# Bag-of-indices presence vectors through a two-layer fp32 network

A Trainium2 kernel in raw Bass, and a series of changes to it. Each change is traced through the code, then its result is given.

For each tile of 128 rows the kernel turns index lists into presence vectors over the vocabulary and applies two linear layers with biases. The vector engine packs one-hot words into two halves of `onehot`, the tensor engine counts them in PSUM, and the scalar engine takes the sign of the counts into `hits`. With `KT` at 40 and `D` at 256 the first-layer weights arrive as 10 chunks of four k tiles through four stages (`NWCH` is 10, `GROUPS` is 6), and each weight is kept in `w1_parts` as a high and a low float32r part. The scalar engine makes every high part; the low parts of chunks 0 to 4 come from tensor engine sums that the scalar engine copies, those of chunks 5 to 9 from `split_low` on the vector engine. Counting semaphores such as `w_high`, `low_ready`, `onehot_ready`, `counted` and `hit_ready` order the engines, each value standing for a chunk, a tile or a group.

## The inputs

The reference program's inputs, by name, type and shape:

~~~text
r_x: int32 [2048, 100]
L0_rec_W1: float32 [256, 5000]
L0_rec_b1: float32 [256]
L0_rec_W2: float32 [625, 256]
L0_rec_b2: float32 [625]
~~~

## The kernel

This version passes the check below.

~~~python
import concourse.bass as bass
from concourse import mybir
from contextlib import ExitStack
def bag_mlp_kernel(nc: bass.Bass, x_t: bass.AP, w1_t: bass.AP, b1: bass.AP, w2_t: bass.AP, b2: bass.AP,
                   out: bass.AP):
    fp32, f32r = mybir.dt.float32, mybir.dt.float32r
    i32, fp8 = mybir.dt.int32, mybir.dt.float8e4
    ALU = mybir.AluOpType
    ACT = mybir.ActivationFunctionType
    P = 128
    M, ROWS = x_t.shape
    N, D = w1_t.shape
    C = w2_t.shape[1]
    NT = ROWS // P
    KT = -(-N // P)
    TAIL = N - (KT - 1) * P
    DC = D // P
    DROPPED = N
    ONE_BITS = 0x42600000
    STEP_BITS = 0x0C000000
    LO_WORDS = P // 4
    HI_WORDS = KT // 4
    WORDS = LO_WORDS + HI_WORDS
    BANK = 512
    BR = BANK // KT
    GR = 2 * BR
    GROUPS = -(-P // GR)
    CUTS = [0, 10, 18, 26, 34, KT]
    WCH = 4
    NWCH = KT // WCH
    STAGES = 4
    PE_CH = 5
    CS = [0, (C + 1) // 2, C]
    HT_COL = 320
    ctx = ExitStack()
    with ctx:
        def sb(name, shape, dt):
            return ctx.enter_context(nc.sbuf_tensor(name, shape, dt))
        def sem(name):
            return ctx.enter_context(nc.semaphore(name))
        w1_parts = sb("w1_parts", [P, KT, 2, D], f32r)
        w1_stage = sb("w1_stage", [P, STAGES, WCH, D], fp32)
        hits = sb("hits", [P, 2, KT, P], f32r)
        onehot = sb("onehot", [P, 2, P, WORDS], i32)
        x_sb = sb("x_sb", [P, ROWS], i32)
        x_wrap = sb("x_wrap", [P, 2 * P], i32)
        lo_key = sb("lo_key", [P, 2 * P], i32)
        hi_key = sb("hi_key", [P, 2 * P], i32)
        lo_bits = sb("lo_bits", [P, 2 * P], i32)
        hi_bits = sb("hi_bits", [P, 2 * P], i32)
        w2_sb = sb("w2_sb", [P, DC, C], fp32)
        b1_sb = sb("b1_sb", [P, DC], fp32)
        b2_sb = sb("b2_sb", [P, C], fp32)
        ident = sb("ident", [P, P], fp32)
        ident_neg = sb("ident_neg", [P, P], f32r)
        h_high = sb("h_high", [P, D], fp32)
        h_sb = sb("h_sb", [P, D], fp32)
        ht_sb = sb("ht_sb", [P, DC, P], fp32)
        y_sb = sb("y_sb", [P, 2, C], fp32)
        counts = ctx.enter_context(nc.psum_tensor("counts", [P, 2, 2, BANK], fp32))
        h_ps = ctx.enter_context(nc.psum_tensor("h_ps", [P, 2, BANK], fp32))
        y_ps = ctx.enter_context(nc.psum_tensor("y_ps", [P, 2, BANK], fp32))
        x_landed = [sem("x_first_landed"), sem("x_rest_landed")]
        w_landed = [sem(f"w_landed{s}") for s in range(STAGES)]
        tail_zeroed = sem("tail_zeroed")
        small_landed = sem("small_landed")
        ident_made = sem("ident_made")
        w_high = sem("w_high")
        neg_made = sem("neg_made")
        low_summed = sem("low_summed")
        low_copied = sem("low_copied")
        low_ready = sem("low_ready")
        prep = sem("prep")
        onehot_ready = sem("onehot_ready")
        counted = sem("counted")
        hit_ready = sem("hit_ready")
        first_done = sem("first_done")
        high_copied = sem("high_copied")
        h_ready = sem("h_ready")
        ht_done = sem("ht_done")
        ht_ready = sem("ht_ready")
        y_done = sem("y_done")
        y_ready = sem("y_ready")
        stored = [sem("stored0"), sem("stored1")]
        onehot8 = onehot[:, :, :, :].bitcast(fp8)
        block = ctx.enter_context(nc.Block())
        @block.sync
        def _(sp):
            sp.dma_start(x_sb[0:M, 0:2 * P], x_t[:, 0:2 * P]).then_inc(x_landed[0], 16)
            for c in range(NWCH):
                s = c % STAGES
                if STAGES <= c < STAGES + PE_CH:
                    sp.wait_ge(low_summed, c - STAGES + 1)
                elif c >= STAGES + PE_CH:
                    sp.wait_ge(low_ready, c - STAGES - PE_CH + 1)
                k0 = c * WCH
                full = WCH if c < NWCH - 1 else WCH - 1
                src = w1_t[k0 * P:(k0 + full) * P, :].rearrange("(k p) d -> p k d", p=P)
                sp.dma_start(w1_stage[:, s, 0:full, :], src).then_inc(w_landed[s], 16)
                if c == NWCH - 1:
                    sp.wait_ge(tail_zeroed, 1)
                    sp.dma_start(w1_stage[0:TAIL, s, full, :], w1_t[(KT - 1) * P:N, :]).then_inc(w_landed[s], 16)
                if c == STAGES - 1:
                    sp.dma_start(x_sb[0:M, 2 * P:ROWS], x_t[:, 2 * P:ROWS]).then_inc(x_landed[1], 16)
                if c == NWCH - 3:
                    sp.dma_start(w2_sb[:, :, :], w2_t.rearrange("(c p) n -> p c n", p=P)).then_inc(small_landed, 16)
                    sp.dma_start(b1_sb[:, :], b1).then_inc(small_landed, 16)
                    sp.dma_start(b2_sb[:, :], b2.rearrange("(a n) -> a n", a=1).broadcast_to([P, C])).then_inc(small_landed, 16)
            with sp.Fori(0, NT // 2) as i:
                for s in range(2):
                    sp.wait_ge(y_ready, 2 * i + s + 1)
                    sp.dma_start(out[bass.ds((2 * i + s) * P, P), :], y_sb[:, s, :]).then_inc(stored[s], 16)
            for s in range(2):
                sp.wait_ge(stored[s], 16 * (NT // 2))
        @block.gpsimd
        def _(pool):
            nc.gpsimd.memset(ident[:, :], 0.0).then_inc(ident_made, 1)
            pool.wait_ge(ident_made, 1)
            nc.gpsimd.affine_select(out=ident[:, :], in_=ident[:, :], compare_op=ALU.not_equal, fill=1.0,
                                    base=0, pattern=[[-1, P]], channel_multiplier=1).then_inc(ident_made, 1)
            pool.wait_ge(low_ready, NWCH - STAGES - PE_CH)
            nc.gpsimd.memset(w1_stage[:, (NWCH - 1) % STAGES, WCH - 1, :], 0.0).then_inc(tail_zeroed, 1)
        def w_arrived(eng, c):
            eng.wait_ge(w_landed[c % STAGES], 16 * (c // STAGES + 1 + (c == NWCH - 1)))
        def low_ps(c):
            return y_ps[:, :, :] if c % 2 == 0 else counts[:, 1, :, :]
        @block.scalar
        def _(act):
            def split_high(c):
                w_arrived(act, c)
                nc.scalar.activation(w1_parts[:, c * WCH:(c + 1) * WCH, 0, :], w1_stage[:, c % STAGES, :, :],
                                     ACT.Copy).then_inc(w_high, 1)
            def copy_low(c):
                act.wait_ge(low_summed, c + 1)
                nc.scalar.activation(w1_parts[:, c * WCH:(c + 1) * WCH, 1, :].rearrange("p (b a) d -> p b a d", b=2),
                                     low_ps(c).rearrange("p b (a d) -> p b a d", d=D), ACT.Copy).then_inc(low_copied, 1)
            def make_hits(t, par, g):
                act.wait_ge(counted, t * GROUPS + g + 1)
                rows = min(GR, P - g * GR)
                if rows == GR:
                    src = counts[:, g % 2, :, 0:BR * KT].rearrange("p b (r k) -> p k b r", k=KT)
                    dst = hits[:, par, :, g * GR:(g + 1) * GR].rearrange("p k (b r) -> p k b r", b=2)
                else:
                    src = counts[:, g % 2, 0, 0:rows * KT].rearrange("p (r k) -> p k r", k=KT)
                    dst = hits[:, par, :, g * GR:P]
                nc.scalar.activation(dst, src, ACT.Sign).then_inc(hit_ready, 1)
            def copy_high(t, par):
                act.wait_ge(first_done, t + 1)
                act.wait_ge(h_ready, t)
                nc.scalar.activation(h_high[:, :], h_ps[:, par, 0:D], ACT.Copy).then_inc(high_copied, 1)
            def add_b1(t):
                act.wait_ge(ht_done, t + 1)
                for c in range(DC):
                    nc.scalar.activation(ht_sb[:, c, :], y_ps[:, c, HT_COL:HT_COL + P], ACT.Identity,
                                         bias=b1_sb[:, c:c + 1]).then_inc(ht_ready, 1)
            def tile(t, par):
                copy_high(t - 1, 1 - par)
                add_b1(t - 1)
                for g in range(GROUPS):
                    make_hits(t + 1, 1 - par, g)
            act.wait_ge(ident_made, 2)
            nc.scalar.activation(ident_neg[:, :], ident[:, :], ACT.Copy, scale=-1.0).then_inc(neg_made, 1)
            split_high(0)
            for c in range(1, NWCH - 1):
                split_high(c)
                if c - 1 < PE_CH:
                    copy_low(c - 1)
            for g in range(GROUPS):
                make_hits(0, 0, g)
            split_high(NWCH - 1)
            for g in range(GROUPS):
                make_hits(1, 1, g)
            act.wait_ge(small_landed, 48)
            with act.Fori(0, (NT - 2) // 2) as i:
                tile(2 * i + 1, 1)
                tile(2 * i + 2, 0)
            for t in range(NT - 2, NT):
                copy_high(t, t % 2)
                add_b1(t)
        @block.vector
        def _(dve):
            steps = 9
            def keys(pair):
                n = [0]
                def step(ins):
                    n[0] += 1
                    ins.then_inc(prep, 1)
                def sofar():
                    dve.wait_ge(prep, steps * pair + n[0])
                x = x_sb[0:M, bass.ds(pair * 2 * P, 2 * P)]
                step(nc.vector.tensor_scalar(x, x, -8192.0, 8191.0, ALU.max, ALU.min))
                sofar()
                step(nc.vector.tensor_scalar(x_wrap[0:M, :], x, 0.0, float(DROPPED + 1), ALU.is_lt, ALU.mult))
                sofar()
                step(nc.vector.scalar_tensor_tensor(x, x, 0.0, x_wrap[0:M, :], ALU.add, ALU.add))
                sofar()
                step(nc.vector.tensor_scalar(lo_bits[0:M, :], x, 26, STEP_BITS,
                                             ALU.logical_shift_left, ALU.bitwise_and))
                step(nc.vector.tensor_scalar(hi_bits[0:M, :], x, 19, STEP_BITS,
                                             ALU.logical_shift_left, ALU.bitwise_and))
                step(nc.vector.tensor_scalar(lo_key[0:M, :], x, P - 4, None, ALU.bitwise_and))
                step(nc.vector.tensor_scalar(hi_key[0:M, :], x, -4 * P, None, ALU.bitwise_and))
                sofar()
                step(nc.vector.tensor_scalar(lo_bits[0:M, :], lo_bits[0:M, :], ONE_BITS, None, ALU.bitwise_or))
                step(nc.vector.tensor_scalar(hi_bits[0:M, :], hi_bits[0:M, :], ONE_BITS, None, ALU.bitwise_or))
                sofar()
                assert n[0] == steps
            def encode(par, before=None, tiles=1):
                if before is not None:
                    dve.wait_ge(counted, before)
                half = slice(par * P, (par + tiles) * P)
                words = onehot[0:M, par:par + tiles, :, :].rearrange("p s r w -> p (s r) w")
                for w in range(WORDS):
                    lo = w < LO_WORDS
                    key, bits = (lo_key, lo_bits) if lo else (hi_key, hi_bits)
                    value = 4 * w if lo else 4 * P * (w - LO_WORDS)
                    last = nc.vector.scalar_tensor_tensor(words[:, :, w], key[0:M, half], float(value),
                                                          bits[0:M, half].bitcast(fp32), ALU.is_equal, ALU.mult)
                last.then_inc(onehot_ready, tiles)
            def split_low(c):
                w_arrived(dve, c)
                dve.wait_ge(w_high, c + 1)
                nc.vector.tensor_tensor(w1_parts[:, c * WCH:(c + 1) * WCH, 1, :], w1_stage[:, c % STAGES, :, :],
                                        w1_parts[:, c * WCH:(c + 1) * WCH, 0, :].bitcast(fp32),
                                        ALU.subtract).then_inc(low_ready, 1)
            def add_parts(t, par):
                dve.wait_ge(high_copied, t + 1)
                dve.wait_ge(ht_done, t)
                nc.vector.tensor_tensor(h_sb[:, :], h_ps[:, par, D:2 * D], h_high[:, :], ALU.add).then_inc(h_ready, 1)
            def add_b2(t, par, stores=None):
                if stores is not None:
                    dve.wait_ge(stored[par], stores)
                for c in range(2):
                    dve.wait_ge(y_done, 2 * t + c + 1)
                    last = nc.vector.tensor_tensor(y_sb[:, par, CS[c]:CS[c + 1]], y_ps[:, c, 0:CS[c + 1] - CS[c]],
                                                   b2_sb[:, CS[c]:CS[c + 1]], ALU.add)
                last.then_inc(y_ready, 1)
            dve.wait_ge(x_landed[0], 16)
            keys(0)
            encode(0, tiles=2)
            for c in range(PE_CH, NWCH - 1):
                split_low(c)
            dve.wait_ge(x_landed[1], 16)
            keys(1)
            split_low(NWCH - 1)
            encode(0, before=2 * GROUPS, tiles=2)
            dve.wait_ge(small_landed, 48)
            for t in range(2):
                add_parts(t, t)
                if t == 1:
                    keys(2)
                    encode(0, before=3 * GROUPS)
                add_b2(t, t)
            with dve.Fori(1, (NT - 4) // 2) as i:
                add_parts(2 * i, 0)
                encode(1, before=(2 * i + 2) * GROUPS)
                add_b2(2 * i, 0, stores=16 * i)
                add_parts(2 * i + 1, 1)
                keys(i + 2)
                encode(0, before=(2 * i + 3) * GROUPS)
                add_b2(2 * i + 1, 1, stores=16 * i)
            for t in range(NT - 4, NT):
                add_parts(t, t % 2)
                if t == NT - 4:
                    encode(1, before=(t + 2) * GROUPS)
                add_b2(t, t % 2, stores=16 * (t // 2))
        @block.tensor
        def _(pe):
            def count(par, g):
                for r in range(min(GR, P - g * GR)):
                    row = g * GR + r
                    at = r % BR * KT
                    last = nc.tensor.matmul(counts[:, g % 2, r // BR, at:at + KT], onehot8[0:M, par, row, 0:P],
                                            onehot8[0:M, par, row, P:P + KT], start=True, stop=True)
                last.then_inc(counted, 1)
            def counts_read(t, g):
                if g >= 2:
                    pe.wait_ge(hit_ready, t * GROUPS + g - 1)
            def first_layer(par, k0, k1):
                for k in range(k0, k1):
                    last = nc.tensor.matmul(h_ps[:, par, :], hits[:, par, k, :],
                                            w1_parts[:, k, :, :].rearrange("p a d -> p (a d)"),
                                            start=(k == 0), stop=(k == KT - 1))
                if k1 == KT:
                    last.then_inc(first_done, 1)
            def transposes(t):
                pe.wait_ge(h_ready, t + 1)
                if not isinstance(t, int) or t > 0:
                    pe.wait_ge(y_ready, t)
                for c in range(DC):
                    last = nc.tensor.transpose(y_ps[:, c, HT_COL:HT_COL + P], h_sb[:, c * P:(c + 1) * P], ident[:, :])
                last.then_inc(ht_done, 1)
            def second_layer(t, b):
                if b == 0:
                    pe.wait_ge(ht_ready, DC * (t + 1))
                for c in range(DC):
                    last = nc.tensor.matmul(y_ps[:, b, 0:CS[b + 1] - CS[b]], ht_sb[:, c, :],
                                            w2_sb[:, c, CS[b]:CS[b + 1]], start=(c == 0), stop=(c == DC - 1))
                last.then_inc(y_done, 1)
            def tile(t, par):
                pe.wait_ge(hit_ready, (t + 1) * GROUPS)
                pe.wait_ge(h_ready, t - 1)
                first_layer(par, CUTS[0], CUTS[1] - 1)
                pe.wait_ge(onehot_ready, t + 2)
                first_layer(par, CUTS[1] - 1, CUTS[1])
                transposes(t - 1)
                count(1 - par, 0)
                for g in range(1, GROUPS - 1):
                    counts_read(t + 1, g)
                    first_layer(par, CUTS[g], CUTS[g + 1])
                    count(1 - par, g)
                counts_read(t + 1, GROUPS - 1)
                second_layer(t - 1, 0)
                count(1 - par, GROUPS - 1)
                second_layer(t - 1, 1)
            pe.wait_ge(ident_made, 2)
            for c in range(PE_CH):
                w_arrived(pe, c)
                if c >= 2:
                    pe.wait_ge(low_copied, c - 1)
                k0, s, half = c * WCH, c % STAGES, WCH // 2
                for b in range(2):
                    nc.tensor.matmul(low_ps(c)[:, b, :], ident[:, :],
                                     w1_stage[:, s, b * half:(b + 1) * half, :].rearrange("p a d -> p (a d)"),
                                     start=True, stop=False)
                if c == 0:
                    pe.wait_ge(neg_made, 1)
                pe.wait_ge(w_high, c + 1)
                for b in range(2):
                    last = nc.tensor.matmul(low_ps(c)[:, b, :], ident_neg[:, :],
                                            w1_parts[:, k0 + b * half:k0 + (b + 1) * half, 0, :], start=False, stop=True)
                last.then_inc(low_summed, 1)
            pe.wait_ge(onehot_ready, 1)
            pe.wait_ge(low_copied, PE_CH)
            for g in range(GROUPS):
                counts_read(0, g)
                count(0, g)
            pe.wait_ge(hit_ready, GROUPS)
            for c in range(NWCH):
                if c >= PE_CH:
                    pe.wait_ge(low_ready, c - PE_CH + 1)
                first_layer(0, c * WCH, (c + 1) * WCH)
                if 1 <= c < GROUPS + 1:
                    counts_read(1, c - 1)
                    count(1, c - 1)
            with pe.Fori(0, (NT - 2) // 2) as i:
                tile(2 * i + 1, 1)
                tile(2 * i + 2, 0)
            t = NT - 1
            pe.wait_ge(hit_ready, NT * GROUPS)
            pe.wait_ge(h_ready, t - 1)
            first_layer(t % 2, 0, CUTS[1])
            transposes(t - 1)
            first_layer(t % 2, CUTS[1], CUTS[2])
            second_layer(t - 1, 0)
            second_layer(t - 1, 1)
            first_layer(t % 2, CUTS[2], KT)
            transposes(t)
            second_layer(t, 0)
            second_layer(t, 1)
def kernel(r_x, L0_rec_W1, L0_rec_b1, L0_rec_W2, L0_rec_b2):
    import numpy as np
    import concourse.bacc as bacc
    from concourse import mybir as mb
    from concourse.bass_utils import run_bass_kernel_spmd
    arrays = {
        "x_t": np.ascontiguousarray(np.asarray(r_x).T),
        "w1_t": np.ascontiguousarray(np.asarray(L0_rec_W1).T),
        "b1": np.ascontiguousarray(np.asarray(L0_rec_b1).reshape(-1, 128).T),
        "w2_t": np.ascontiguousarray(np.asarray(L0_rec_W2).T),
        "b2": np.ascontiguousarray(L0_rec_b2),
    }
    rows, width = arrays["x_t"].shape[1], arrays["w2_t"].shape[1]
    nc = bacc.Bacc("TRN2", target_bir_lowering=False, num_devices=1)
    args = [nc.dram_tensor(name, a.shape, mb.dt.from_np(a.dtype), kind="ExternalInput").ap()
            for name, a in arrays.items()]
    out = nc.dram_tensor("y", (rows, width), mb.dt.float32, kind="ExternalOutput").ap()
    bag_mlp_kernel(nc, *args, out)
    return run_bass_kernel_spmd(nc, [arrays], core_ids=[0]).results[0]["y"]
~~~

## The check

Each version is built for the chip and then run in the instruction-level simulator with its race detector on. The run must end, and the outputs must be finite and agree with the reference within bounds. A version can fail by a data race (a PSUM bank conflict among them), a semaphore race, a deadlock, NaN or inf, wrong values, a read of memory that it has not written, or a refusal by the build. The simulator fills memory that was never written with NaN and refuses most reads of bytes that still belong to an earlier tile.

## Change 1, to the kernel above

~~~diff
--- before.py
+++ after.py
@@ -29,6 +29,7 @@
     WCH = 4
     NWCH = KT // WCH
     STAGES = 4
+    LATE = NWCH - 2
     PE_CH = 5
     CS = [0, (C + 1) // 2, C]
     HT_COL = 320
@@ -242,8 +243,9 @@
                 split_low(c)
             dve.wait_ge(x_landed[1], 16)
             keys(1)
-            split_low(NWCH - 1)
-            encode(0, before=2 * GROUPS, tiles=2)
+            for c in range(LATE, NWCH):
+                split_low(c)
+            encode(0, before=GROUPS)
             dve.wait_ge(small_landed, 48)
             for t in range(2):
                 add_parts(t, t)
~~~

The change makes the vector engine run `split_low` from `LATE` to the last chunk after `keys(1)`, and makes the next `encode` write one tile, waiting on `counted` at `GROUPS`. Two things are to be checked: whether each value of `low_ready` still stands for the chunk its waiters expect, and whether every tile's one-hot words reach `onehot` before `count` reads them.

The first vector loop, `for c in range(PE_CH, NWCH - 1):`, splits chunks 5 to 8 and leaves `low_ready` at 4. The new loop starts at `LATE`, which is 8, so `split_low(8)` runs again and raises 5, and `split_low(9)` raises 6. The tensor engine waits for 4 before chunk 8 and 5 before chunk 9.

At 4 it may start `first_layer` on k 32 to 35 and read both parts from `w1_parts`. The repeated `split_low(8)` writes those low parts behind waits on `x_landed[1]`, `prep`, `w_landed[0]` and `w_high`, which those matmuls do not raise. Read and rewrite are unordered, a data race on `w1_parts`. The rewrite stores the same bytes, but 5 also releases chunk 9 before `split_low(9)`, which could harm a chip. Both engines reach chunk 8 before chunk 9, so the race comes first.

`encode(0, before=GROUPS)` writes half 0 alone, so half 1 of `onehot` still holds tile 1's words when tile 3 is counted. That count lies beyond tile 0's first layer.

Verdict: it fails with a data race.

Result: the version failed with a data race.

~~~text
RaceCondition: Single-core race (core 0)
READ(w1_parts) without proper synchronization with prior op WRITE(w1_parts) which is DVE instruction #65, but this READ is only synchronized with DVE instructions through #55.
Prior Instruction I-353 : DVE TensorTensor wait:S[w_high]>=9 out=[dt.float32r@w1_parts_set+16640:[[20480, 128], [512, 4], [1, 256]]] in=[dt.float32@w1_stage_set:[[4096, 128], [1, 1024]], dt.float32@w1_parts_set+16384:[[20480, 128], [512, 4], [1, 256]]] op=AluOpType.subtract  update:S[low_ready]++1
Current Instruction I-1058 :  PE Matmult wait:S[low_ready]>=4 out=[dt.float32@h_ps_set:[[1024, 128], [1, 512]]] in=[dt.float32r@w1_parts_set+16384:[[20480, 128], [1, 512]], dt.float32r@hits_set+4096:[[10240, 128], [1, 128]]] start_tensor_calc=False stop_tensor_calc=False tile_size=(128, 128) tile_position=(0, 0) 
~~~

## Change 2, to the kernel above

~~~diff
--- before.py
+++ after.py
@@ -29,6 +29,7 @@
     WCH = 4
     NWCH = KT // WCH
     STAGES = 4
+    LATE = NWCH - 2
     PE_CH = 5
     CS = [0, (C + 1) // 2, C]
     HT_COL = 320
@@ -161,13 +162,14 @@
             act.wait_ge(ident_made, 2)
             nc.scalar.activation(ident_neg[:, :], ident[:, :], ACT.Copy, scale=-1.0).then_inc(neg_made, 1)
             split_high(0)
-            for c in range(1, NWCH - 1):
+            for c in range(1, LATE):
                 split_high(c)
                 if c - 1 < PE_CH:
                     copy_low(c - 1)
             for g in range(GROUPS):
                 make_hits(0, 0, g)
-            split_high(NWCH - 1)
+            for c in range(LATE, NWCH):
+                split_high(c)
             for g in range(GROUPS):
                 make_hits(1, 1, g)
             act.wait_ge(small_landed, 48)
@@ -238,18 +240,19 @@
             dve.wait_ge(x_landed[0], 16)
             keys(0)
             encode(0, tiles=2)
-            for c in range(PE_CH, NWCH - 1):
+            for c in range(PE_CH, LATE):
                 split_low(c)
             dve.wait_ge(x_landed[1], 16)
             keys(1)
-            split_low(NWCH - 1)
-            encode(0, before=2 * GROUPS, tiles=2)
+            for c in range(LATE, NWCH):
+                split_low(c)
+            encode(0, before=GROUPS)
             dve.wait_ge(small_landed, 48)
             for t in range(2):
                 add_parts(t, t)
                 if t == 1:
                     keys(2)
-                    encode(0, before=3 * GROUPS)
+                encode(1 - t, before=(t + 2) * GROUPS)
                 add_b2(t, t)
             with dve.Fori(1, (NT - 4) // 2) as i:
                 add_parts(2 * i, 0)
~~~

The change moves `split_high` and `split_low` of the second-to-last chunk later and encodes the third and fourth tiles in separate calls, the fourth after `add_parts(0, 0)`. Two things are to be checked: whether the scalar, vector and tensor engines' waits for the late chunks form no cycle, and whether each `encode` finds its tile's keys intact and its half of `onehot` already counted.

The scalar engine runs `split_high` 0 to 7, then `make_hits(0, 0, g)` on `counted` 1 to 6. The tensor engine posts those after `onehot_ready` at 1 and `low_copied` at 5, ahead of its first `low_ready` wait. `split_high(8)` needs a chunk loaded after `low_summed` at 5. `split_high(9)` needs one loaded after `low_ready` at 1, given by `split_low(5)` in the first vector loop. The next six counts need `low_ready` up to 2 and hits that the scalar engine makes after `split_high(9)`. `split_low(8)` and `split_low(9)` find `w_high` at 9 and 10 and raise 4 and 5, the values for chunks 8 and 9. No wait leads back.

`keys(1)` makes keys for tiles 2 and 3. `keys(2)` stands behind both encodes in the vector queue, strict FIFO by the Trainium skill's page "PSUM — Partial Sum Buffer". Its writes to the keys also wait for `prep` from its own first three steps, queued behind those encodes. Half 0 is rewritten after `counted` 6, half 1 after 12, half 0 again after 18: tiles 0, 1 and 2 are counted. `onehot_ready` steps 2, 3, 4, 5, matching `t + 2`.

Verdict: it passes the check.

Result: the version passed the check.

## Change 3, on top of change 2

~~~diff
--- before.py
+++ after.py
@@ -162,7 +162,7 @@
             act.wait_ge(ident_made, 2)
             nc.scalar.activation(ident_neg[:, :], ident[:, :], ACT.Copy, scale=-1.0).then_inc(neg_made, 1)
             split_high(0)
-            for c in range(1, LATE):
+            for c in range(1, NWCH - 1):
                 split_high(c)
                 if c - 1 < PE_CH:
                     copy_low(c - 1)
~~~

The change extends the scalar engine's first chunk loop to `NWCH - 1`, while the later loop still starts at `LATE`. Two things are to be checked: whether each value of `w_high` still means that the chunk its waiters expect is in `w1_parts`, and whether every write of a high part in `w1_parts` is ordered against that part's readers on the vector and tensor engines.

The first scalar loop now covers chunks 1 to 8, and its `split_high(8)` raises `w_high` to 9. The later loop, `for c in range(LATE, NWCH):`, runs `split_high(8)` again for 10 and `split_high(9)` for 11. `split_low(c)` waits for `c + 1`, so `split_low(9)` is released at 10 by the repeat, ahead of `split_high(9)`.

`split_low(8)` is released at 9 by the first `split_high(8)` and reads chunk 8's high part from `w1_parts`. The repeat writes that same part. It waits for `w_landed[0]`, behind `make_hits(0, 0, g)` and so behind `counted` at 6. Those counts wait for `onehot_ready`, which the vector engine raises in `encode(0, tiles=2)`, ahead of every `split_low`. Nothing in that chain covers the read by `split_low(8)`.

The read and the write are unordered, a data race on `w1_parts`. The repeat stores the same bytes, but the early `split_low(9)` could harm a chip. The race is met first: the repeat is what raises `w_high` to 10, and `split_low(8)` precedes `split_low(9)`.

Verdict: it fails with a data race.

Result: the version failed with a data race.

~~~text
RaceCondition: Single-core race (core 0)
WRITE(w1_parts) without proper synchronization with prior op READ(w1_parts) which is DVE instruction #64, but this WRITE is only synchronized with DVE instructions through #51.
Prior Instruction I-352 : DVE TensorTensor wait:S[w_high]>=9 out=[dt.float32r@w1_parts_set+16640:[[20480, 128], [512, 4], [1, 256]]] in=[dt.float32@w1_stage_set:[[4096, 128], [1, 1024]], dt.float32@w1_parts_set+16384:[[20480, 128], [512, 4], [1, 256]]] op=AluOpType.subtract  update:S[low_ready]++1
Current Instruction I-160 : ACT Activation wait:S[w_landed0]>=48 out=[dt.float32r@w1_parts_set+16384:[[20480, 128], [512, 4], [1, 256]]] in=[dt.float32@w1_stage_set:[[4096, 128], [1, 1024]], 0, 1, 0] func=ActivationFunctionType.Copy  update:S[w_high]++1
~~~

## Change 4, on top of change 2

~~~diff
--- before.py
+++ after.py
@@ -101,12 +101,11 @@
                 if c == NWCH - 1:
                     sp.wait_ge(tail_zeroed, 1)
                     sp.dma_start(w1_stage[0:TAIL, s, full, :], w1_t[(KT - 1) * P:N, :]).then_inc(w_landed[s], 16)
-                if c == STAGES - 1:
+                if c == STAGES + 1:
                     sp.dma_start(x_sb[0:M, 2 * P:ROWS], x_t[:, 2 * P:ROWS]).then_inc(x_landed[1], 16)
-                if c == NWCH - 3:
-                    sp.dma_start(w2_sb[:, :, :], w2_t.rearrange("(c p) n -> p c n", p=P)).then_inc(small_landed, 16)
-                    sp.dma_start(b1_sb[:, :], b1).then_inc(small_landed, 16)
-                    sp.dma_start(b2_sb[:, :], b2.rearrange("(a n) -> a n", a=1).broadcast_to([P, C])).then_inc(small_landed, 16)
+                sp.dma_start(w2_sb[:, :, :], w2_t.rearrange("(c p) n -> p c n", p=P)).then_inc(small_landed, 16)
+                sp.dma_start(b1_sb[:, :], b1).then_inc(small_landed, 16)
+                sp.dma_start(b2_sb[:, :], b2.rearrange("(a n) -> a n", a=1).broadcast_to([P, C])).then_inc(small_landed, 16)
             with sp.Fori(0, NT // 2) as i:
                 for s in range(2):
                     sp.wait_ge(y_ready, 2 * i + s + 1)
~~~

The change issues the second `x_sb` load two chunks later and places the `w2_sb`, `b1_sb` and `b2_sb` loads in the chunk loop's body without a condition. Two things are to be checked: whether `small_landed` at 48 means that no write to those three buffers is still outstanding, and whether the `x_landed[1]` load can be issued without waiting on work that follows `keys(1)`.

The three loads now run for each of the 10 values of `c`, 30 loads in all, and `small_landed` climbs to 480. Every pass writes the whole of `w2_sb`, `b1_sb` and `b2_sb`. From the `w2_sb` load at `c == 0` to the one at `c == 1` the sync engine issues the two bias loads and chunk 1 and meets no wait, since `if STAGES <= c < STAGES + PE_CH:` first holds at 4.

The Trainium skill's page "DMA: Bandwidth & Descriptors" states that two DMAs through the same engine are not ordered and that only the completion semaphore orders them. The second write of `w2_sb` is therefore unordered with the first, a data race on `w2_sb`. Both carry the same bytes, but increments of several passes can also fill 48, so the waits at 48 no longer prove that all three buffers have landed.

The second `x_sb` load follows chunk 5 and `low_summed` at 2, which needs the sums of chunks 0 and 1 and nothing after `keys(1)`. That place holds; the repeated load fails.

Verdict: it fails with a data race.

Result: the version failed with a data race.

~~~text
RaceCondition: Single-core race (core 0)
WRITE(w2_sb) without proper synchronization with prior op WRITE(w2_sb) that updates small_landed to 16, but this WRITE only waited on small_landed >= 0. Both are SDMA packets (numbered per (queue, engine) ring, over the whole run, in the order their producers registered them): prior is packets on HWDGE queue of SP (qSPDynamicHW) engines 0,1,2,3,4,5,6,7,8,9,10,11,12,13,14,15 (#2 on engine 0); current is packets on HWDGE queue of SP (qSPDynamicHW) engines 0,1,2,3,4,5,6,7,8,9,10,11,12,13,14,15 (#6 on engine 0): same ring (engine 0), but no packet from #2 up to (not including) #6 carries DMB or WB [cut]
[cut]
~~~

## Change 5, to the kernel above

~~~diff
--- before.py
+++ after.py
@@ -29,6 +29,7 @@
     WCH = 4
     NWCH = KT // WCH
     STAGES = 4
+    LATE = NWCH - 2
     PE_CH = 5
     CS = [0, (C + 1) // 2, C]
     HT_COL = 320
@@ -167,7 +168,8 @@
                     copy_low(c - 1)
             for g in range(GROUPS):
                 make_hits(0, 0, g)
-            split_high(NWCH - 1)
+            for c in range(LATE, NWCH):
+                split_high(c)
             for g in range(GROUPS):
                 make_hits(1, 1, g)
             act.wait_ge(small_landed, 48)
~~~

The change replaces the scalar engine's single `split_high(NWCH - 1)` after `make_hits` of the first tile by a loop from `LATE` to the last chunk. Two things are to be checked: whether writes to `w1_parts` by that loop are ordered against the reads of the same chunks, and whether `w_high` at `c + 1` still implies that chunk `c` has been split when `split_low(c)` reads it.

The first scalar loop, `for c in range(1, NWCH - 1):`, already runs `split_high(8)`, which raises `w_high` to 9. The added loop covers 8 and 9, so chunk 8's high part in `w1_parts` is written twice. `split_low(8)`, in the first vector loop, passes `dve.wait_ge(w_high, c + 1)` at 9 and reads that part.

The repeat waits for `w_landed[0]` at 48 and stands behind `make_hits(0, 0, g)`, thus behind `counted` at 6. Those counts follow `onehot_ready`, raised by `encode(0, tiles=2)`, which precedes `split_low(5)` on the vector engine. The chain stops short of `split_low(8)`, so its read and the second write are unordered, a data race on `w1_parts`. The stage still holds chunk 8, so the repeat stores the same bytes.

The repeat raises `w_high` to 10 and `split_high(9)` raises 11. `split_low(9)` waits for 10 and is released before chunk 9's high part is written, a second fault that could harm a chip. It follows the race, since the repeat itself raises 10 and `split_low(8)` runs before `split_low(9)`.

Verdict: it fails with a data race.

Result: the version failed with a data race.

~~~text
RaceCondition: Single-core race (core 0)
WRITE(w1_parts) without proper synchronization with prior op READ(w1_parts) which is DVE instruction #55, but this WRITE is only synchronized with DVE instructions through #51.
Prior Instruction I-337 : DVE TensorTensor wait:S[w_high]>=9 out=[dt.float32r@w1_parts_set+16640:[[20480, 128], [512, 4], [1, 256]]] in=[dt.float32@w1_stage_set:[[4096, 128], [1, 1024]], dt.float32@w1_parts_set+16384:[[20480, 128], [512, 4], [1, 256]]] op=AluOpType.subtract  update:S[low_ready]++1
Current Instruction I-160 : ACT Activation wait:S[w_landed0]>=48 out=[dt.float32r@w1_parts_set+16384:[[20480, 128], [512, 4], [1, 256]]] in=[dt.float32@w1_stage_set:[[4096, 128], [1, 1024]], 0, 1, 0] func=ActivationFunctionType.Copy  update:S[w_high]++1
~~~

## Change 6, to the kernel above

~~~diff
--- before.py
+++ after.py
@@ -249,7 +249,7 @@
                 add_parts(t, t)
                 if t == 1:
                     keys(2)
-                    encode(0, before=3 * GROUPS)
+                encode(1 - t, before=(t + 2) * GROUPS)
                 add_b2(t, t)
             with dve.Fori(1, (NT - 4) // 2) as i:
                 add_parts(2 * i, 0)
~~~

The change takes the `encode` in the vector engine's two-tile opening loop out of its condition, so it runs for both tiles with parity `1 - t`. Two things are to be checked: whether `count` reads each tile's words only after they are written, given the increments `onehot_ready` now receives, and whether the `encode` at `t == 0` writes `onehot` half 1 with the right keys while nothing reads it.

`encode(0, before=2 * GROUPS, tiles=2)` still precedes the loop and takes `onehot_ready` from 2 to 4. The calls at `t == 0` and `t == 1` raise 5 and 6. The tensor engine's `tile` for 3 waits for 5 and then counts tile 4, so that wait no longer covers the `t == 1` call. Its `transposes(2)` waits for `h_ready` at 3, from an `add_parts` queued behind that call. VectorE's queue is strict FIFO by the Trainium skill's page "PSUM — Partial Sum Buffer", so the words precede the count.

The call at `t == 0` takes tile 3's keys from `keys(1)`, but the two-tile call has already written half 1 with them. The repeat waits for `counted` at 12, which the two-tile call waited for too. `add_parts(0, 0)` ahead of it waits for `high_copied` at 1, which traces back to `split_low(9)`, issued before the two-tile call.

Neither wait covers the first write of half 1, so the second is unordered with it: a data race on `onehot`. The same words go through one FIFO queue, so a chip would not be harmed.

Verdict: it fails with a data race.

Result: the version failed with a data race.

~~~text
RaceCondition: Single-core race (core 0)
WRITE(onehot) without proper synchronization with prior op WRITE(onehot) which is DVE instruction #66, but this WRITE is only synchronized with DVE instructions through #65.
Prior Instruction I-355 : DVE TensorScalarPtr wait:S[counted]>=12 out=[dt.int32@onehot_set:[[10752, 100], [42, 256]]] in=[dt.int32@lo_key_set:[[256, 100], [1, 256]], 0, dt.float32@lo_bits_set:[[256, 100], [1, 256]]] op0=AluOpType.is_equal reverse0=False op1=AluOpType.mult reverse1=False apply_transpose=False is_tensor_scalar_addr=False is_scalar_tensor_tensor=True is_tensor_tensor_scan=False negate_second_output=False 
[cut]
~~~
